# A change to a kernel

A Trainium2 kernel in raw Bass. Each change is traced through the code before it is run; then its result is given, and at the end why.

## The inputs

From the reference program:

~~~python
kernel_name = 'mk_adj_resnorm_d2_adj_r2_6af5ce'
_drawn_inputs = setup_inputs
def setup_inputs(seed: int=0):
    np.random.seed(seed)
    _w = jnp.asarray
    def _rec_inputs():
        import jax
        import jax.numpy as jnp
        _gk = jax.random.key(seed)
        x = -0.000929 + 1 * jax.random.normal(jax.random.fold_in(_gk, 1), (8, 2048, 64), jnp.float32)
        _a = jax.random.bernoulli(jax.random.fold_in(_gk, 2), 0.00390625, (8, 2048, 2048))
        _a = jnp.logical_or(_a, jnp.swapaxes(_a, -1, -2))
        _a = jnp.logical_or(_a, jnp.eye(2048, dtype=bool))
        _af = _a.astype(jnp.float32)
        _af = _af * jax.random.uniform(jax.random.fold_in(_gk, 3), (8, 2048, 2048), jnp.float32, 0.05, 1)
        adj = _af
        return (x, adj)
    x, adj = _rec_inputs()
    def _L0_gnn_setup():
        import jax, jax.numpy as jnp
        import numpy as np
        B, N, C, R = (4, 2048, 64, 16)
        EPS = 1e-12
        key = jax.random.key(seed)
        k_x, k_w, k_u = jax.random.split(key, 3)
        x = jax.random.normal(k_x, (B, N, C), dtype=jnp.float32)
        W = jax.random.uniform(k_w, (B, N, N), dtype=jnp.float32)
        U = 0.01 * jax.random.normal(k_u, (N, R), dtype=jnp.float32)
        w_scale = jnp.asarray(1.0, dtype=jnp.float32)
        return {'x': x, 'W': W, 'U': U, 'w_scale': w_scale}
    _L0_gnn_all = _L0_gnn_setup()
    _L0_gnn_in = {k: v for k, v in _L0_gnn_all.items() if k in ('U', 'w_scale')}
    del _L0_gnn_all
    def _L1_gnn_setup():
        import jax, jax.numpy as jnp
        import numpy as np
        B, N, F_IN, F_OUT = (128, 256, 64, 64)
        key = jax.random.key(seed)
        k1, k2, k3, k4 = jax.random.split(key, 4)
        stdv = 1.0 / np.sqrt(F_OUT)
        inp = jax.random.normal(k1, (B, N, F_IN), dtype=jnp.float32)
        adj = jax.random.uniform(k2, (B, N, N), dtype=jnp.float32)
        weight = jax.random.uniform(k3, (F_IN, F_OUT), minval=-stdv, maxval=stdv, dtype=jnp.float32)
        bias = jax.random.uniform(k4, (F_OUT,), minval=-stdv, maxval=stdv, dtype=jnp.float32)
        return {'input': inp, 'adj': adj, 'weight': weight, 'bias': bias}
    _L1_gnn_all = _L1_gnn_setup()
    _L1_gnn_in = {k: v for k, v in _L1_gnn_all.items() if k in ('weight', 'bias')}
    del _L1_gnn_all
    return {'x': x, 'adj': adj, 'L0_gnn_U': _L0_gnn_in['U'], 'L0_gnn_w_scale': _L0_gnn_in['w_scale'], 'L1_gnn_weight': _L1_gnn_in['weight'], 'L1_gnn_bias': _L1_gnn_in['bias']}
def setup_inputs(seed=0):
    import zlib
    import numpy as np
    out = dict(_drawn_inputs(seed))
    spreads = {}
    factors = {'L0_gnn_U': 64.0}
    for name, (base, spread) in spreads.items():
        noise = np.random.default_rng([zlib.crc32(name.encode()), seed]).standard_normal(out[name].shape)
        drawn = base * np.exp(spread * noise) if base else spread * noise
        out[name] = jnp.asarray(drawn.astype(out[name].dtype))
    for name, factor in factors.items():
        out[name] = (out[name] * factor).astype(out[name].dtype)
    return out
~~~

## The kernel

This version passes the check below.

~~~python
from contextlib import ExitStack
import concourse.bass as bass
from concourse import mybir
F32 = mybir.dt.float32
BF16 = mybir.dt.bfloat16
I32 = mybir.dt.int32
ALU = mybir.AluOpType
ACT = mybir.ActivationFunctionType
AX_X = mybir.AxisListType.X
P = 128
CHUNK = 4
CW = CHUNK * P
DEG_EPS = 1e-12
LN_EPS = 1e-5
LEFT_PARTS = (0, 0, 0, 1, 1, 1, 2, 2)
RIGHT_PARTS = (0, 1, 2, 0, 1, 2, 0, 1)
EARLY = 4
IN_MIX = 2
LEAD = 8
BEHIND = (2, 2, 2, 2, 2, 1, 1, 2, 2, 1, 1, 0)
BY_ONES = 2
FIRST = 4
IN_TURN = 3
SUMS_AHEAD = 7
KT = 8
Z_ORDER = (2, 3, 1, 0)
ROOT_GUESS = 0x5F3759DF
ROOT_ROUNDS = 3
ROOT_STEPS = 2 + 3 * ROOT_ROUNDS
DEG_STEPS = 3 + ROOT_STEPS
N0_STEPS = 8 + ROOT_STEPS
Y_READ = 1
N1_STEPS = 7 + ROOT_STEPS
def build_chunks(T):
    return [(j, g, list(range(CHUNK * g, min(CHUNK * g + CHUNK, j + 1)))) for j in range(T) for g in range(j // CHUNK + 1)]
def diagonal(i):
    return ("diagonal", i, list(range(i + 1, CHUNK * (i // CHUNK) + CHUNK)))
def above(g, i):
    return ("above", i, list(range(CHUNK * g, CHUNK * g + CHUNK)))
def mix_plan():
    def diagonals(i):
        return ("turn", [[diagonal(i), diagonal(i + 2)], [diagonal(i + 1), diagonal(i + 5)],
                         [diagonal(i + 4), diagonal(i + 6)]])
    def turn(*units):
        return ("turn", [[above(g, i)] for g, i in units])
    return [diagonals(0),
            ("rows", 0, [8, 9, 10]),
            ("weight",), turn((1, 0), (1, 1), (1, 2)), ("turn_out",),
            ("rows", 0, [11, 12, 13, 4]),
            turn((1, 3), (2, 0), (3, 0)),
            ("rows", 0, [5, 6, 7, 14]),
            turn((2, 1), (3, 1), (2, 2)),
            ("rows", 0, [0, 1, 2, 3, 15]),
            ("rows", 1, [0]),
            diagonals(8),
            ("turn_y",),
            ("rows", 1, [1]),
            turn((3, 2), (2, 3), (3, 3)),
            ("rows", 1, [12, 2]),
            turn((2, 4), (3, 4), (2, 5)),
            ("rows", 1, [13, 3]),
            turn((3, 5), (2, 6), (3, 6)),
            ("rows", 1, [14, 4]),
            turn((2, 7), (3, 7), (3, 8)),
            ("rows", 1, [5, 6]),
            turn((3, 9), (3, 10), (3, 11)),
            ("rows", 1, [7]), ("piece", 0), ("rows", 1, [8]), ("piece", 1),
            ("build", [0, 1, 2], [0, 1]),
            ("rows", 1, [9, 10]),
            ("build", [3], [2, 3]),
            ("rows", 1, [11, 15])]
def chunk_groups(chunks):
    return [list(range(c, c + 3)) for c in range(FIRST, len(chunks), 3)]
def window_plan(T, chunks):
    n = IN_MIX + LEAD
    groups = chunk_groups(chunks)
    plan = [("piece", IN_MIX), ("turn", 0)] + [("piece", k) for k in range(IN_MIX + 1, n)]
    for group, behind in zip(groups, BEHIND):
        plan += [("chunk", c) for c in group] + [("gate", c) for c in group]
        for _ in range(behind):
            plan.append(("piece", n))
            n += 1
    return plan, n
def graph_layers(nc, x, adj, u, w_scale, weight, bias, out):
    B, N, C = x.shape
    R = u.shape[1]
    T = N // P
    G = T // CHUNK
    chunks = build_chunks(T)
    NCH = len(chunks)
    plan_of_mix = mix_plan()
    entries = [entry for step in plan_of_mix if step[0] == "turn" for entry in step[1]]
    units = [unit for entry in entries for unit in entry]
    fulls = [unit for unit in units if unit[0] == "above"]
    NE, NU, NF = len(entries), len(units), len(fulls)
    done_by = [sum(len(entry) for entry in entries[:e + 1]) for e in range(NE)]
    unit_at = {(unit[1], unit[2][0] // CHUNK): n for n, unit in enumerate(units)}
    tile_at = {(unit[1], unit[2][0] // CHUNK): n for n, unit in enumerate(fulls)}
    PHASES = G // 2
    HALF = T // PHASES
    spread_order = list(range(EARLY, HALF)) + [0] + list(range(HALF, T)) + list(range(1, EARLY))
    next_order = [row for row in spread_order if row >= EARLY]
    pieces = [(m, h) for m in spread_order for h in range(G // 2)]
    NP = len(pieces)
    ONES_FROM = T - BY_ONES
    SUMMED = sum(1 for j, g, _ in chunks if 0 < j < ONES_FROM and CHUNK * g < j)
    first_of_row = {}
    for c, (j, _, _) in enumerate(chunks):
        first_of_row.setdefault(j, c)
    adj_rows = adj.rearrange("b (r p) n -> b r p n", p=P)
    x_tiles = x.rearrange("b (t p) c -> b p t c", p=P)
    out_tiles = out.rearrange("b (t p) c -> b p t c", p=P)
    def place(row, par):
        return row if row >= EARLY or par == 0 else T + row
    def loads(row, b, t, n):
        again = row // HALF + 1
        return 16 * ((1 + again) * (b if row >= EARLY else t) + (1 if n == 1 else 1 + again))
    with ExitStack() as ctx:
        def sb(name, shape, dt=F32):
            return ctx.enter_context(nc.sbuf_tensor(name, shape, dt))
        def pb(name, shape, dt=F32):
            return ctx.enter_context(nc.psum_tensor(name, shape, dt))
        def sem(name):
            return ctx.enter_context(nc.semaphore(name))
        rows = sb("rows", [P, T + EARLY, N])
        xs = sb("xs", [P, 2, T, C])
        shared = sb("shared", [P, N])
        z = shared[:, 0:T * C].rearrange("p (t c) -> p t c", c=C)
        u_left = sb("u_left", [P, N], BF16)
        u_right = sb("u_right", [P, N], BF16)
        kt_more = sb("kt_more", [P, KT - 2, CW])
        kt = [shared[:, T * C:T * C + CW], shared[:, T * C + CW:T * C + 2 * CW]] + [kt_more[:, k, :] for k in range(KT - 2)]
        yt = sb("yt", [P, 2, CW])
        ut = sb("ut", [P, G // 2, CW])
        sums = sb("sums", [P, CW])
        square = sb("square", [P, T, C])
        part = square[:, HALF:2 * HALF]
        ident = sb("ident", [P, P])
        ident_b = sb("ident_b", [P, P], BF16)
        ones = sb("ones", [P, 32])
        weight2 = sb("weight2", [P, P])
        bias_b = sb("bias_b", [P, 1, C])
        scale_b = sb("scale_b", [P, 1])
        row_sums = sb("row_sums", [P, T, G])
        row_sum = sb("row_sum", [P, T])
        deg = sb("deg", [P, T])
        deg_fix = sb("deg_fix", [P, T])
        d = sb("d", [P, T])
        d_out = sb("d_out", [P, T])
        n0_mean = sb("n0_mean", [P, HALF])
        n0_var = sb("n0_var", [P, HALF])
        n0_fix = sb("n0_fix", [P, HALF])
        n0_inv = sb("n0_inv", [P, HALF])
        n1_mean = sb("n1_mean", [P, T])
        n1_var = sb("n1_var", [P, T])
        n1_fix = sb("n1_fix", [P, T])
        n1_inv = sb("n1_inv", [P, T])
        zero = sb("zero", [P, 1])
        warm = sb("warm", [P, 1])
        ps_a = pb("ps_a", [P, 2, CW])
        ps_t = pb("ps_t", [P, 2, CW])
        ps_o = pb("ps_o", [P, 2, CW])
        ps_c = pb("ps_c", [P, CW])
        ps_v = pb("ps_v", [P, CW])
        u_in = rows[:, T + 2, 0:T * R].rearrange("p (t r) -> p t r", r=R)
        u_rest = rows[:, T + 2, 512:512 + T * R].rearrange("p (t r) -> p t r", r=R)
        u_rest2 = rows[:, T + 2, 1024:1024 + T * R].rearrange("p (t r) -> p t r", r=R)
        u_part = rows[:, T + 2, 1536:1536 + 3 * T * R // 2].bitcast(BF16).rearrange("p (s t r) -> p s t r", s=3, r=R)
        u_stack = rows[:, T + 3, :].bitcast(BF16).rearrange("p (e t s r) -> p e t s r", e=2, t=T, r=R)
        adj_in = [sem(f"adj_in{r}") for r in range(T + EARLY)]
        square_in = [sem(f"square_in{g}") for g in range(G)]
        zero_set = sem("zero_set")
        x_in = [sem("x_in0"), sem("x_in1")]
        u_in_done = sem("u_in_done")
        const_in = sem("const_in")
        ident_0 = sem("ident_0")
        ident_1 = sem("ident_1")
        weight_zero = sem("weight_zero")
        const_set = sem("const_set")
        u_split = sem("u_split")
        left_stacked = sem("left_stacked")
        u_turned = sem("u_turned")
        u_ready = sem("u_ready")
        gate_ready = sem("gate_ready")
        gate_done = sem("gate_done")
        flip_ready = sem("flip_ready")
        sum_done = sem("sum_done")
        acc_step = sem("acc_step")
        sums_zero = sem("sums_zero")
        k_done = sem("k_done")
        col_ready = sem("col_ready")
        col_out = sem("col_out")
        col_turned = sem("col_turned")
        deg_step = sem("deg_step")
        z_ready = sem("z_ready")
        scale_done = sem("scale_done")
        kt_ready = sem("kt_ready")
        kt_done = sem("kt_done")
        kt_used = sem("kt_used")
        y_ready = sem("y_ready")
        y_out = sem("y_out")
        y_turned = sem("y_turned")
        n0_step = sem("n0_step")
        x1_ready = sem("x1_ready")
        row_used = sem("row_used")
        u_out = sem("u_out")
        half_spread = sem("half_spread")
        o_ready = sem("o_ready")
        o_out = sem("o_out")
        f_ready = sem("f_ready")
        n1_step = sem("n1_step")
        n1_read = sem("n1_read")
        out_ready = sem("out_ready")
        stored = sem("stored")
        def by_node(a):
            return a.rearrange("q (p t) -> q p t", t=T)
        turn_banks = [ps_t[:, 0, :], ps_t[:, 1, :], ps_c[:, :]]
        def gate_bank(c):
            if c < FIRST:
                return (ps_a[:, 0, :], ps_v[:, :])[c % 2]
            return (ps_a[:, 0, :], ps_a[:, 1, :], ps_v[:, :])[(c - FIRST) % 3]
        def by_tile(ps, half):
            return ps[:, half, :].bitcast(BF16).rearrange("q (t p) -> q p t", t=T // 2)
        block = ctx.enter_context(nc.Block())
        @block.sync
        def _(sp):
            def load_row(b, t, par, row):
                sp.dma_start(rows[:, place(row, par), :], adj_rows[b, row]).then_inc(adj_in[place(row, par)], 16)
            def store(b, par):
                sp.wait_ge(out_ready, b + 1)
                sp.dma_start(out_tiles[b], xs[:, par]).then_inc(stored, 16)
            def behind_the_mix(b, t, par, spread_before=True, last=False):
                if not last:
                    if spread_before:
                        sp.wait_ge(row_used, T * b)
                    else:
                        sp.wait_ge(u_ready, 4)
                    for row in range(EARLY):
                        load_row(b + 1, t + par, 1 - par, row)
                if spread_before:
                    store(b - 1, 1 - par)
                sp.wait_ge(y_ready, PHASES * b + 1)
                for row in range(CHUNK, HALF):
                    load_again(b, par, row, 0, HALF)
                for row in range(CHUNK):
                    load_again(b, par, row, 0, CHUNK)
                for g in (2, 3):
                    sp.wait_ge(kt_ready, NE * b + last_turned(g, HALF))
                    for row in range(CHUNK * g, CHUNK * g + CHUNK):
                        load_again(b, par, row, 0, HALF)
                if not last:
                    load_next(b, t, par, 0)
                sp.wait_ge(y_ready, PHASES * b + PHASES)
                for k, row in enumerate(range(HALF, T, 2)):
                    for near in (row, row + 1):
                        load_again(b, par, near, HALF, CHUNK * (near // CHUNK + 1))
                    if not last and k < IN_TURN:
                        load_next(b, t, par, 1 + k)
            def last_turned(g, before):
                return 1 + max(e for e, entry in enumerate(entries) for _, i, cols in entry
                               if i < before and cols[0] // CHUNK == g)
            def load_again(b, par, row, lo, hi):
                sp.dma_start(rows[:, place(row, par), lo * P:hi * P], adj_rows[b, row][:, lo * P:hi * P]).then_inc(
                    adj_in[place(row, par)], 16)
            def load_next(b, t, par, n):
                row = next_order[n]
                sp.wait_ge(row_used, T * b + spread_order.index(row) + 1)
                load_row(b + 1, t + par, 1 - par, row)
            def behind_the_spread(b, t, par, spread_before=True):
                for n in range(1 + IN_TURN, T - EARLY):
                    load_next(b, t, par, n)
                if spread_before:
                    sp.wait_ge(stored, 16 * b)
                sp.dma_start(xs[:, 1 - par], x_tiles[b + 1]).then_inc(x_in[1 - par], 16)
            sp.dma_start(u_in, u.rearrange("(p t) r -> p t r", p=P)).then_inc(u_in_done, 16)
            for g in range(G):
                for row in range(CHUNK * g):
                    sp.dma_start(rows[:, row, g * CW:(g + 1) * CW],
                                 adj_rows[0, row][:, g * CW:(g + 1) * CW]).then_inc(square_in[g], 16)
                for row in range(CHUNK * g, CHUNK * g + CHUNK):
                    load_again(0, 0, row, 0, CHUNK * (g + 1))
            sp.wait_ge(weight_zero, 1)
            for q in range(2):
                half = slice(C * q, C * q + C)
                sp.dma_start(weight2[half, half], weight).then_inc(const_in, 16)
            sp.dma_start(bias_b[:, 0, :], bias.partition_broadcast(P)).then_inc(const_in, 16)
            sp.dma_start(scale_b[:, :], w_scale.partition_broadcast(P)).then_inc(const_in, 16)
            sp.dma_start(xs[:, 0], x_tiles[0]).then_inc(x_in[0], 16)
            behind_the_mix(0, 0, 0, spread_before=False)
            behind_the_spread(0, 0, 0, spread_before=False)
            for t in range(B // 2 - 1):
                behind_the_mix(2 * t + 1, t, 1)
                behind_the_spread(2 * t + 1, t, 1)
                behind_the_mix(2 * t + 2, t + 1, 0)
                behind_the_spread(2 * t + 2, t + 1, 0)
            behind_the_mix(B - 1, B // 2 - 1, 1, last=True)
            for h in range(G // 2):
                tiles = slice(h * T // 2, (h + 1) * T // 2)
                sp.wait_ge(out_ready, B + h)
                sp.dma_start(out_tiles[B - 1][:, tiles], xs[:, 0, tiles]).then_inc(stored, 16)
            sp.wait_ge(stored, 16 * (B + 1))
        @block.gpsimd
        def _(pool):
            pool.memset(ident[:, :], 0.0).then_inc(ident_0, 1)
            pool.memset(shared[:, :], 0.0).then_inc(sums_zero, 1)
            pool.wait_ge(ident_0, 1)
            pool.affine_select(out=ident[:, :], in_=ident[:, :], compare_op=ALU.not_equal, fill=1.0, base=0,
                               pattern=[[-1, P]], channel_multiplier=1).then_inc(ident_1, 1)
            def column_sums(b, par):
                base = SUMMED * b
                pool.wait_ge(sums_zero, b + 1)
                n = 0
                for c, (j, g, blocks) in enumerate(chunks):
                    w = P * len([i for i in blocks if i < j])
                    if j >= ONES_FROM or not w:
                        continue
                    pool.wait_ge(k_done, NCH * b + c + 1)
                    if n:
                        pool.wait_ge(acc_step, base + n)
                    acc = shared[:, g * CW:g * CW + w]
                    pool.tensor_tensor(acc, acc, rows[:, place(j, par), g * CW:g * CW + w], ALU.add).then_inc(acc_step, 1)
                    n += 1
            column_sums(0, 0)
            column_sums(1, 1)
            for t in range(B // 2 - 1):
                column_sums(2 * t + 2, 0)
                column_sums(2 * t + 3, 1)
        @block.tensor
        def _(pe):
            def build_chunk(b, t, par, c):
                j, g, blocks = chunks[c]
                w = P * len(blocks)
                bank = turn_banks[c % 3]
                if b == 0 and j % CHUNK == 0 and j and g == 0:
                    pe.wait_ge(square_in[j // CHUNK], 16 * j)
                if first_of_row[j] == c:
                    pe.wait_ge(adj_in[place(j, par)], loads(j, b, t, 1))
                if c >= 3:
                    pe.wait_ge(sum_done, NCH * b + c - 2)
                elif b > 0:
                    pe.wait_ge(kt_done, NU * (b - 1) + done_by[NE - 3 + c])
                for k, i in enumerate(blocks):
                    last = pe.transpose(bank[:, k * P:(k + 1) * P],
                                        rows[:, place(i, par), j * P:(j + 1) * P], ident[:, :])
                last.then_inc(flip_ready, 1)
            def gate_chunk(b, c):
                j, g, blocks = chunks[c]
                w = P * len(blocks)
                if c in (2, 3, 4):
                    pe.wait_ge(k_done, NCH * b + c - 1)
                elif c >= 6:
                    pe.wait_ge(k_done, NCH * b + c - 2)
                if b > 0:
                    if c == 0:
                        pe.wait_ge(y_out, PHASES * (b - 1) + 1)
                    elif c == 1:
                        pe.wait_ge(n0_step, N0_STEPS * PHASES * (b - 1) + Y_READ)
                    elif c == 5:
                        pe.wait_ge(y_out, PHASES * b)
                    elif c == 6:
                        pe.wait_ge(n0_step, N0_STEPS * (PHASES * b - 1) + Y_READ)
                pe.matmul(gate_bank(c)[:, 0:w], u_left[:, j * P:(j + 1) * P], u_right[:, g * CW:g * CW + w],
                          start=True, stop=True).then_inc(gate_ready, 1)
            def column_sums(b, par, j):
                if j == ONES_FROM:
                    pe.wait_ge(acc_step, SUMMED * (b + 1))
                    pe.wait_ge(sum_done, NCH * (b + 1))
                    for g in range(G):
                        pe.matmul(ps_c[32 * g:32 * g + 32, :], ones[:, :], shared[:, g * CW:(g + 1) * CW],
                                  start=True, stop=False, skip_group_check=True)
                for g in range(G):
                    w = min(CW, (j - CHUNK * g) * P)
                    pe.wait_ge(k_done, NCH * b + first_of_row[j] + g + 1)
                    last = pe.matmul(ps_c[32 * g:32 * g + 32, 0:w], ones[:, :],
                                     rows[:, place(j, par), g * CW:g * CW + w],
                                     start=False, stop=(j == T - 1), skip_group_check=True)
                if j == T - 1:
                    last.then_inc(col_ready, 1)
            def turn_sums(b):
                pe.wait_ge(col_out, b + 1)
                pe.wait_ge(k_done, NCH * (b + 1))
                if b > 0:
                    pe.wait_ge(n0_step, N0_STEPS * PHASES * b)
                for k in range(CHUNK):
                    last = pe.transpose(ps_v[:, k * P:(k + 1) * P], sums[:, k * P:(k + 1) * P], ident[:, :])
                last.then_inc(col_turned, 1)
            def turn_k(b, par, e):
                if e < 2:
                    pe.wait_ge(k_done, NCH * b + NCH)
                elif e == 2:
                    pe.wait_ge(col_out, b + 1)
                else:
                    pe.wait_ge(kt_done, NU * b + done_by[e - 3])
                lane = 0
                for _, i, cols in entries[e]:
                    for j in cols:
                        last = pe.transpose(turn_banks[e % 3][:, lane * P:(lane + 1) * P],
                                            rows[:, place(j, par), i * P:(i + 1) * P], ident[:, :])
                        lane += 1
                last.then_inc(kt_ready, 1)
            def product(b, par, phase, i, first):
                if phase == 0:
                    pe.wait_ge(z_ready, G * b + Z_ORDER.index(i // CHUNK) + 1)
                for half in range(2):
                    g = 2 * phase + half
                    if (i, g) in unit_at:
                        pe.wait_ge(kt_done, NU * b + unit_at[i, g] + 1)
                    if (i, g) in tile_at:
                        moving = kt[tile_at[i, g] % KT][:, :]
                    else:
                        moving = rows[:, place(i, par), g * CW:(g + 1) * CW]
                    last = pe.matmul(ps_a[C * half:C * half + C, phase, :], z[:, i], moving,
                                     start=first, stop=True, skip_group_check=True)
                    if (i, g) in tile_at:
                        last.then_inc(kt_used, 1)
                return last
            def mix_batch(b, par, spread_before):
                e, began = len(plan_of_mix[0][1]), -1
                for step in plan_of_mix[1:]:
                    if step[0] == "turn":
                        for _ in step[1]:
                            turn_k(b, par, e)
                            e += 1
                    elif step[0] == "rows":
                        phase = step[1]
                        if began >= 0 and phase != began:
                            last.then_inc(y_ready, 1)
                        for i in step[2]:
                            last = product(b, par, phase, i, phase != began)
                            began = phase
                    elif step[0] == "turn_y":
                        turn_y(b, 0)
                    elif step[0] == "piece":
                        piece(b, b // 2, par, step[1])
                    elif step[0] == "build":
                        if b < B - 1:
                            for c in step[1]:
                                build_chunk(b + 1, b // 2 + par, 1 - par, c)
                            for c in step[2]:
                                gate_chunk(b + 1, c)
                    elif spread_before:
                        for h in range(G // 2):
                            (times_weight if step[0] == "weight" else turn_out)(b - 1, h)
                last.then_inc(y_ready, 1)
            def turn_y(b, phase):
                pe.wait_ge(y_out, PHASES * b + phase + 1)
                if phase == 0:
                    pe.wait_ge(scale_done, b + 1)
                else:
                    pe.wait_ge(n0_step, N0_STEPS * (PHASES * b + phase - 1) + Y_READ)
                    if b < B - 1:
                        pe.wait_ge(k_done, NCH * (b + 1) + FIRST)
                for k in range(CHUNK):
                    last = pe.transpose(ps_v[:, k * P:(k + 1) * P], yt[:, phase, k * P:(k + 1) * P], ident[:, :])
                last.then_inc(y_turned, 1)
            def piece(b, t, par, n):
                m, h = pieces[n]
                final = T - 1 if b == B - 1 else spread_order[-1]
                if n == 0 and b > 0:
                    pe.wait_ge(n1_read, 2 * b)
                if h == 0 or b == B - 1:
                    pe.wait_ge(x1_ready, PHASES * b + m // HALF + 1)
                    pe.wait_ge(adj_in[place(m, par)], loads(m, b, t, 2))
                for q in range(2):
                    g = 2 * h + q
                    last = pe.matmul(ps_o[C * q:C * q + C, h, :], xs[:, par, m, :],
                                     rows[:, place(m, par), g * CW:(g + 1) * CW],
                                     start=(m == spread_order[0]), stop=(m == final), skip_group_check=True)
                if b == B - 1 and m == final:
                    last.then_inc(half_spread, 1)
                elif h == G // 2 - 1:
                    last.then_inc(row_used, 1)
            def times_weight(b, h):
                pe.wait_ge(u_out, 2 * b + h + 1)
                pe.wait_ge(const_in, 64)
                pe.matmul(ps_o[:, h, :], weight2[:, :], ut[:, h, :], start=True, stop=True,
                          skip_group_check=True).then_inc(o_ready, 1)
            def turn_out(b, h):
                pe.wait_ge(o_out, 2 * b + h + 1)
                for k in range(CHUNK):
                    last = pe.transpose(ps_o[:, h, k * P:(k + 1) * P], ut[:, h, k * P:(k + 1) * P], ident[:, :])
                last.then_inc(f_ready, 1)
            plan, planned = window_plan(T, chunks)
            def window(b, t, par):
                for what, n in plan:
                    if what == "piece":
                        piece(b, t, par, n)
                    elif what == "turn":
                        turn_y(b, PHASES - 1)
                    elif what == "chunk":
                        build_chunk(b + 1, t + par, 1 - par, n)
                    else:
                        gate_chunk(b + 1, n)
                close_build(b + 1, 1 - par)
                for n in range(planned, NP):
                    piece(b, t, par, n)
            def close_build(b, par):
                for j in range(ONES_FROM, T):
                    column_sums(b, par, j)
                turn_k(b, par, 0)
                turn_k(b, par, 1)
                turn_sums(b)
                turn_k(b, par, 2)
            def turn_stack(e, ps):
                for half in range(2):
                    for tt in range(T // 2):
                        last = pe.transpose(ps[:, half, :].bitcast(BF16)[:, tt * P:(tt + 1) * P],
                                            u_stack[:, e, half * T // 2 + tt].rearrange("p s r -> p (s r)"), ident_b[:, :])
                    last.then_inc(u_turned, 1)
            pe.wait_ge(ident_1, 1)
            for c in range(3):
                build_chunk(0, 0, 0, c)
            pe.wait_ge(const_set, 3)
            pe.wait_ge(left_stacked, 3)
            turn_stack(0, ps_o)
            for c in range(3, 5):
                build_chunk(0, 0, 0, c)
            pe.wait_ge(u_split, 5 + 3)
            turn_stack(1, ps_a)
            for c in range(5, SUMS_AHEAD):
                build_chunk(0, 0, 0, c)
            pe.wait_ge(u_ready, 4)
            for c in range(SUMS_AHEAD):
                gate_chunk(0, c)
            for group in chunk_groups(chunks)[1:]:
                for c in group:
                    build_chunk(0, 0, 0, c)
                for c in group:
                    gate_chunk(0, c)
            close_build(0, 0)
            for b in range(B - 1):
                mix_batch(b, b % 2, b > 0)
                window(b, b // 2, b % 2)
            mix_batch(B - 1, 1, True)
            early = [n for n, (m, _) in enumerate(pieces) if m < HALF and n >= IN_MIX]
            late = [n for n, (m, _) in enumerate(pieces) if m >= HALF]
            order = [[n for n in some if pieces[n][1] == h] for some in (early, late) for h in range(G // 2)]
            for part, some in enumerate(order):
                for k, n in enumerate(some):
                    piece(B - 1, B // 2 - 1, 1, n)
                    if part == 0 and k == 1:
                        turn_y(B - 1, PHASES - 1)
                    if part == 3 and k == 1:
                        times_weight(B - 1, 0)
                    if part == 3 and k == 3:
                        turn_out(B - 1, 0)
            times_weight(B - 1, 1)
            turn_out(B - 1, 1)
        @block.scalar
        def _(act):
            def gate(b, c):
                j, g, blocks = chunks[c]
                w = P * len(blocks)
                act.wait_ge(gate_ready, NCH * b + c + 1)
                act.activation(gate_bank(c)[:, 0:w], gate_bank(c)[:, 0:w], ACT.Sigmoid).then_inc(gate_done, 1)
            def degrees(b):
                act.wait_ge(col_ready, b + 1)
                act.copy(sums[:, :], ps_c[:, :]).then_inc(col_out, 1)
            def spread_out(b):
                act.wait_ge(row_used, T * b + T)
                for h in range(G // 2):
                    act.copy(ut[:, h, :], ps_o[:, h, :]).then_inc(u_out, 1)
            def leave_out(b, h):
                act.wait_ge(o_ready, 2 * b + h + 1)
                act.copy(ut[:, h, :], ps_o[:, h, :]).then_inc(o_out, 1)
            def mix_batch(b, spread_before):
                def turn(e):
                    act.wait_ge(kt_ready, NE * b + e + 1)
                    lane = 0
                    for kind, i, cols in entries[e]:
                        w = len(cols) * P
                        if kind == "above":
                            f = tile_at[i, cols[0] // CHUNK]
                            if f >= KT:
                                act.wait_ge(kt_used, NF * b + f - KT + 1)
                            to = kt[f % KT][:, :]
                        else:
                            to = rows[:, place(i, b % 2), cols[0] * P:(cols[-1] + 1) * P]
                        act.copy(to, turn_banks[e % 3][:, lane:lane + w]).then_inc(kt_done, 1)
                        lane += w
                def leave(phase):
                    act.wait_ge(y_ready, PHASES * b + phase + 1)
                    act.copy(yt[:, phase, :], ps_a[:, phase, :]).then_inc(y_out, 1)
                e, left = 0, 0
                for step in plan_of_mix:
                    if step[0] == "turn":
                        for _ in step[1]:
                            turn(e)
                            e += 1
                    elif step[0] == "weight" and spread_before:
                        for h in range(G // 2):
                            leave_out(b - 1, h)
                    elif step[0] == "build" and b < B - 1:
                        for c in step[2]:
                            gate(b + 1, c)
                    elif step[0] == "rows" and step[1] != left:
                        leave(left)
                        left = step[1]
                leave(left)
            def clear_sums():
                act.copy(shared[:, :], zero[:, :].to_broadcast([P, N])).then_inc(sums_zero, 1)
            def build(b, first):
                if b > 0:
                    clear_sums()
                for c in range(first, NCH):
                    gate(b, c)
                degrees(b)
            act.wait_ge(zero_set, 1)
            act.activation(warm[:, :], zero[:, :], ACT.Sigmoid)
            for part in range(3):
                act.wait_ge(u_split, 2 * part + 1)
                slots = [s for s in range(len(LEFT_PARTS)) if LEFT_PARTS[s] == part]
                act.copy(u_stack[:, 0, :, slots[0]:slots[-1] + 1, :],
                         u_part[:, part].unsqueeze(2).to_broadcast([P, T, len(slots), R])).then_inc(left_stacked, 1)
            for half in range(2):
                act.wait_ge(u_turned, half + 1)
                act.copy(by_node(u_left[:, :])[:, :, half * T // 2:(half + 1) * T // 2], by_tile(ps_o, half)).then_inc(u_ready, 1)
            act.wait_ge(u_turned, 4)
            act.copy(by_node(u_right[:, :])[:, :, T // 2:T], by_tile(ps_a, 1)).then_inc(u_ready, 1)
            act.wait_ge(const_set, 3)
            build(0, 0)
            mix_batch(0, False)
            build(1, FIRST)
            spread_out(0)
            for t in range(B // 2 - 1):
                mix_batch(2 * t + 1, True)
                build(2 * t + 2, FIRST)
                spread_out(2 * t + 1)
                mix_batch(2 * t + 2, True)
                build(2 * t + 3, FIRST)
                spread_out(2 * t + 2)
            mix_batch(B - 1, True)
            for h in range(G // 2):
                act.wait_ge(half_spread, h + 1)
                act.copy(ut[:, h, :], ps_o[:, h, :]).then_inc(u_out, 1)
                leave_out(B - 1, h)
        @block.vector
        def _(dve):
            def inverse_root(link, inv, v, fix):
                bits = inv.bitcast(I32)
                link(dve.tensor_scalar(bits, v.bitcast(I32), 1, None, ALU.logical_shift_right))
                link(dve.tensor_scalar(bits, bits, -1, ROOT_GUESS, ALU.mult, ALU.add))
                for _ in range(ROOT_ROUNDS):
                    link(dve.scalar_tensor_tensor(fix, v, -0.5, inv, ALU.mult, ALU.mult))
                    link(dve.tensor_tensor(fix, fix, inv, ALU.mult))
                    link(dve.scalar_tensor_tensor(inv, fix, 1.5, inv, ALU.add, ALU.mult))
            def add(b, par, c):
                j, g, blocks = chunks[c]
                w = P * len(blocks)
                k = rows[:, place(j, par), g * CW:g * CW + w]
                dve.wait_ge(flip_ready, NCH * b + c + 1)
                dve.tensor_tensor(k, k, turn_banks[c % 3][:, 0:w], ALU.add).then_inc(sum_done, 1)
            def multiply(b, par, c):
                j, g, blocks = chunks[c]
                w = P * len(blocks)
                k = rows[:, place(j, par), g * CW:g * CW + w]
                dve.wait_ge(gate_done, NCH * b + c + 1)
                dve.wait_ge(sum_done, NCH * b + c + 1)
                dve.scalar_tensor_tensor(k, k, 1.0, gate_bank(c)[:, 0:w], ALU.mult, ALU.mult,
                                         accum_out=row_sums[:, j, g:g + 1]).then_inc(k_done, 1)
            def build_first(b, par):
                for some, ready in ([0, 1, 2], [0, 1]), ([3], [2, 3]):
                    for c in some:
                        add(b, par, c)
                    for c in ready:
                        multiply(b, par, c)
            def build(b, par, groups):
                for group in groups:
                    for c in group:
                        add(b, par, c)
                    for c in group:
                        multiply(b, par, c)
            def degrees(b, t, par):
                base = DEG_STEPS * b
                dve.wait_ge(k_done, NCH * b + NCH)
                dve.tensor_reduce(row_sum[:, :], row_sums[:, :, :], AX_X, ALU.add).then_inc(deg_step, 1)
                dve.wait_ge(deg_step, base + 1)
                dve.wait_ge(col_turned, b + 1)
                col = ps_v[:, :].rearrange("p (k g r) -> p g k r", k=CHUNK, r=32)[:, :, :, 0]
                dve.tensor_tensor(deg[:, :].rearrange("p (g k) -> p g k", k=CHUNK),
                                  row_sum[:, :].rearrange("p (g k) -> p g k", k=CHUNK), col, ALU.add).then_inc(deg_step, 1)
                dve.wait_ge(deg_step, base + 2)
                dve.tensor_scalar(deg[:, :], deg[:, :], 0.5, DEG_EPS, ALU.mult, ALU.max).then_inc(deg_step, 1)
                dve.wait_ge(deg_step, base + 3)
                step = [3]
                def link(ins):
                    step[0] += 1
                    ins.then_inc(deg_step, 1)
                    dve.wait_ge(deg_step, base + step[0])
                inverse_root(link, d[:, :], deg[:, :], deg_fix[:, :])
                dve.wait_ge(x_in[par], 16 * t + 16)
                for g in Z_ORDER:
                    s = slice(CHUNK * g, CHUNK * g + CHUNK)
                    dve.tensor_tensor(z[:, s, :], xs[:, par, s, :],
                                      d[:, s].unsqueeze(2).to_broadcast([P, CHUNK, C]), ALU.mult).then_inc(z_ready, 1)
                dve.wait_ge(const_in, 64)
                dve.tensor_scalar(d_out[:, :], d[:, :], scale_b[:, 0:1], 0.5, ALU.mult, ALU.mult).then_inc(scale_done, 1)
                dve.wait_ge(scale_done, b + 1)
            def norm0(b, par, phase):
                base = N0_STEPS * (PHASES * b + phase)
                step = [0]
                def link(ins):
                    step[0] += 1
                    ins.then_inc(n0_step, 1)
                    dve.wait_ge(n0_step, base + step[0])
                s = slice(HALF * phase, HALF * phase + HALF)
                xv = xs[:, par, s, :]
                by_half = xv.rearrange("p (h k) c -> p h k c", h=2)
                y = ps_v[:, :].rearrange("p (k h c) -> p h k c", k=CHUNK, h=2)
                dv = d_out[:, s].rearrange("p (h k) -> p h k", h=2).unsqueeze(3).to_broadcast([P, 2, CHUNK, C])
                sq = square[:, 0:HALF]
                dve.wait_ge(y_turned, PHASES * b + phase + 1)
                link(dve.tensor_tensor(part.rearrange("p (h k) c -> p h k c", h=2), y, dv, ALU.mult))
                link(dve.tensor_tensor(xv, xv, part, ALU.add))
                link(dve.tensor_reduce(n0_mean[:, :], xv, AX_X, ALU.add))
                link(dve.tensor_scalar(n0_mean[:, :], n0_mean[:, :], 1.0 / C, None, ALU.mult))
                link(dve.tensor_tensor(xv, xv, n0_mean[:, :].unsqueeze(2).to_broadcast([P, HALF, C]), ALU.subtract))
                link(dve.tensor_tensor(sq, xv, xv, ALU.mult))
                link(dve.tensor_reduce(n0_var[:, :], sq, AX_X, ALU.add))
                link(dve.tensor_scalar(n0_var[:, :], n0_var[:, :], 1.0 / C, LN_EPS, ALU.mult, ALU.add))
                inverse_root(link, n0_inv[:, :], n0_var[:, :], n0_fix[:, :])
                dve.tensor_tensor(xv, xv, n0_inv[:, :].unsqueeze(2).to_broadcast([P, HALF, C]),
                                  ALU.mult).then_inc(x1_ready, 1)
                dve.wait_ge(x1_ready, PHASES * b + phase + 1)
            def norm1_first(b, par, h, to):
                dve.wait_ge(f_ready, 2 * b + h + 1)
                x1, s = [xs[:, v, h * T // 2:(h + 1) * T // 2, :].rearrange("p (q k) c -> p k q c", k=CHUNK)
                         for v in (par, to)]
                f = ps_o[:, h, :].rearrange("p (k q c) -> p k q c", k=CHUNK, c=C)
                dve.tensor_tensor(s, x1, f, ALU.add).then_inc(n1_read, 1)
                dve.wait_ge(n1_read, 2 * b + h + 1)
            def norm1(run, par, tiles):
                step = [0]
                size = tiles.stop - tiles.start
                def link(ins):
                    step[0] += 1
                    ins.then_inc(n1_step, 1)
                    dve.wait_ge(n1_step, N1_STEPS * run + step[0])
                xv = xs[:, par, tiles]
                mean, var, sq = n1_mean[:, tiles], n1_var[:, tiles], square[:, tiles]
                link(dve.tensor_tensor(xv, xv, bias_b[:, :, :].to_broadcast([P, size, C]), ALU.add))
                link(dve.tensor_reduce(mean, xv, AX_X, ALU.add))
                link(dve.tensor_scalar(mean, mean, 1.0 / C, None, ALU.mult))
                link(dve.tensor_tensor(xv, xv, mean.unsqueeze(2).to_broadcast([P, size, C]), ALU.subtract))
                link(dve.tensor_tensor(sq, xv, xv, ALU.mult))
                link(dve.tensor_reduce(var, sq, AX_X, ALU.add))
                link(dve.tensor_scalar(var, var, 1.0 / C, LN_EPS, ALU.mult, ALU.add))
                inv = n1_inv[:, tiles]
                inverse_root(link, inv, var, n1_fix[:, tiles])
                dve.tensor_tensor(xv, xv, inv.unsqueeze(2).to_broadcast([P, size, C]),
                                  ALU.mult).then_inc(out_ready, 1)
            def mix_batch(b, par, spread_before):
                if spread_before:
                    for h in range(G // 2):
                        norm1_first(b - 1, 1 - par, h, 1 - par)
                    norm1(b - 1, 1 - par, slice(0, T))
                norm0(b, par, 0)
                if b < B - 1:
                    build_first(b + 1, 1 - par)
                norm0(b, par, 1)
            dve.memset(zero[:, :], 0.0).then_inc(zero_set, 1)
            dve.memset(weight2[:, :], 0.0).then_inc(weight_zero, 1)
            dve.memset(ones[:, :], 1.0).then_inc(const_set, 1)
            dve.memset(row_sums[:, :, :], 0.0).then_inc(const_set, 1)
            dve.wait_ge(ident_1, 1)
            dve.tensor_copy(ident_b[:, :], ident[:, :]).then_inc(const_set, 1)
            dve.wait_ge(const_set, 3)
            split = [0]
            def link(ins):
                split[0] += 1
                ins.then_inc(u_split, 1)
                dve.wait_ge(u_split, split[0])
            dve.wait_ge(u_in_done, 16)
            link(dve.tensor_copy(u_part[:, 0], u_in))
            link(dve.tensor_tensor(u_rest, u_in, u_part[:, 0], ALU.subtract))
            link(dve.tensor_copy(u_part[:, 1], u_rest))
            link(dve.tensor_tensor(u_rest2, u_rest, u_part[:, 1], ALU.subtract))
            link(dve.tensor_copy(u_part[:, 2], u_rest2))
            for lo in range(0, len(RIGHT_PARTS), 3):
                hi = min(lo + 3, len(RIGHT_PARTS))
                link(dve.tensor_copy(u_stack[:, 1, :, lo:hi, :],
                                     u_part[:, 0:hi - lo].rearrange("p s t r -> p t s r")))
            for c in range(5):
                add(0, 0, c)
            dve.wait_ge(u_turned, 3)
            dve.tensor_copy(by_node(u_right[:, :])[:, :, 0:T // 2], by_tile(ps_a, 0)).then_inc(u_ready, 1)
            for c in range(5, SUMS_AHEAD):
                add(0, 0, c)
            for c in range(SUMS_AHEAD):
                multiply(0, 0, c)
            build(0, 0, chunk_groups(chunks)[1:])
            degrees(0, 0, 0)
            mix_batch(0, 0, False)
            build(1, 1, chunk_groups(chunks))
            degrees(1, 0, 1)
            for t in range(B // 2 - 1):
                mix_batch(2 * t + 1, 1, True)
                build(2 * t + 2, 0, chunk_groups(chunks))
                degrees(2 * t + 2, t + 1, 0)
                mix_batch(2 * t + 2, 0, True)
                build(2 * t + 3, 1, chunk_groups(chunks))
                degrees(2 * t + 3, t + 1, 1)
            mix_batch(B - 1, 1, True)
            dve.wait_ge(stored, 16 * (B - 1))
            for h in range(G // 2):
                tiles = slice(h * T // 2, (h + 1) * T // 2)
                norm1_first(B - 1, 1, h, 0)
                norm1(B - 1 + h, 0, tiles)
_INS = ["x", "adj", "L0_gnn_U", "L0_gnn_w_scale", "L1_gnn_weight", "L1_gnn_bias"]
def kernel(**inputs):
    import numpy as _np
    import concourse.bacc as _bacc
    from concourse import mybir as _mybir
    from concourse.bass_utils import run_bass_kernel_spmd as _run
    nc = _bacc.Bacc("TRN2", target_bir_lowering=False, num_devices=1, dynamic_dma_scratch_size=2048)
    arrays, args = {}, []
    for name in _INS:
        a = _np.ascontiguousarray(inputs[name])
        if a.ndim == 0:
            a = a.reshape(1)
        arrays[f"in_{name}"] = a
        args.append(nc.dram_tensor(f"in_{name}", a.shape, _mybir.dt.from_np(a.dtype), kind="ExternalInput").ap())
    out = nc.dram_tensor("out", inputs["x"].shape, F32, kind="ExternalOutput").ap()
    graph_layers(nc, *args, out)
    r = _run(nc, [arrays], core_ids=[0])
    return r.results[0]["out"]
~~~

## The check

Each version is built for the chip and then run in the instruction-level simulator with its race detector on. The run must end, and the outputs must be finite and agree with the reference within bounds. A version can fail by a data race, a semaphore race, a deadlock, NaN or inf, wrong values, a read of memory that it has not written, or a refusal by the build. The simulator fills memory that was never written with NaN and refuses most reads of bytes that still belong to an earlier tile. The race detector takes semaphore waits and drains, with what follows from them, as order. Queue order serves between TensorE's matmuls and transposes, except in the row-tile case below; on another engine it does not order a compute instruction's write after an earlier compute instruction's read, whatever the distance. It also counts as data races, when nothing orders them, two engines on one PSUM bank and 32-partition quadrant, reads included; two matmuls from different row tiles of one tiling mode into one bank and quadrant; and two Pool instructions in which different Q7 cores both read or both write the same 16 partitions, the cores being counted from each operand's start partition. A wait on an engine's compute instruction covers its earlier compute instructions. Most reads of SBUF or PSUM bytes last written under another tensor's name are refused, padding included.

## Change 1, to the kernel above

~~~diff
--- before.py
+++ after.py
@@ -22,6 +22,7 @@
 FIRST = 4
 IN_TURN = 3
 SUMS_AHEAD = 7
+ON_TENSOR = (10, 13, 16, 19, 22, 25, 26, 28, 29, 34, 37)
 KT = 8
 Z_ORDER = (2, 3, 1, 0)
 ROOT_GUESS = 0x5F3759DF
@@ -104,6 +105,9 @@
     NP = len(pieces)
     ONES_FROM = T - BY_ONES
     SUMMED = sum(1 for j, g, _ in chunks if 0 < j < ONES_FROM and CHUNK * g < j)
+    BY_HAND = NCH - len(ON_TENSOR)
+    def sums_by(b, c):
+        return sum(1 for k in range(c + 1) if k not in ON_TENSOR) if b == 0 else BY_HAND + NCH * (b - 1) + c + 1
     first_of_row = {}
     for c, (j, _, _) in enumerate(chunks):
         first_of_row.setdefault(j, c)
@@ -335,13 +339,19 @@
                     pe.wait_ge(square_in[j // CHUNK], 16 * j)
                 if first_of_row[j] == c:
                     pe.wait_ge(adj_in[place(j, par)], loads(j, b, t, 1))
-                if c >= 3:
-                    pe.wait_ge(sum_done, NCH * b + c - 2)
+                summed = b == 0 and c in ON_TENSOR
+                if b == 0 and c - 3 in ON_TENSOR:
+                    pe.wait_ge(k_done, c - 2)
+                elif c >= 3:
+                    pe.wait_ge(sum_done, sums_by(b, c - 3))
                 elif b > 0:
                     pe.wait_ge(kt_done, NU * (b - 1) + done_by[NE - 3 + c])
                 for k, i in enumerate(blocks):
                     last = pe.transpose(bank[:, k * P:(k + 1) * P],
                                         rows[:, place(i, par), j * P:(j + 1) * P], ident[:, :])
+                if summed:
+                    last = pe.matmul(bank[:, 0:w], ident[:, :], rows[:, place(j, par), g * CW:g * CW + w],
+                                     start=False, stop=True, skip_group_check=True)
                 last.then_inc(flip_ready, 1)
             def gate_chunk(b, c):
                 j, g, blocks = chunks[c]
@@ -364,7 +374,7 @@
             def column_sums(b, par, j):
                 if j == ONES_FROM:
                     pe.wait_ge(acc_step, SUMMED * (b + 1))
-                    pe.wait_ge(sum_done, NCH * (b + 1))
+                    pe.wait_ge(sum_done, sums_by(b, NCH - 1))
                     for g in range(G):
                         pe.matmul(ps_c[32 * g:32 * g + 32, :], ones[:, :], shared[:, g * CW:(g + 1) * CW],
                                   start=True, stop=False, skip_group_check=True)
@@ -552,7 +562,13 @@
                 j, g, blocks = chunks[c]
                 w = P * len(blocks)
                 act.wait_ge(gate_ready, NCH * b + c + 1)
-                act.activation(gate_bank(c)[:, 0:w], gate_bank(c)[:, 0:w], ACT.Sigmoid).then_inc(gate_done, 1)
+                to = gate_bank(c)[:, 0:w]
+                if b == 0 and c in ON_TENSOR:
+                    n = ON_TENSOR.index(c)
+                    if n >= KT - 2:
+                        act.wait_ge(k_done, ON_TENSOR[n - KT + 2] + 1)
+                    to = kt[2 + n % (KT - 2)][:, 0:w]
+                act.activation(to, gate_bank(c)[:, 0:w], ACT.Sigmoid).then_inc(gate_done, 1)
             def degrees(b):
                 act.wait_ge(col_ready, b + 1)
                 act.copy(sums[:, :], ps_c[:, :]).then_inc(col_out, 1)
@@ -645,6 +661,8 @@
                     link(dve.tensor_tensor(fix, fix, inv, ALU.mult))
                     link(dve.scalar_tensor_tensor(inv, fix, 1.5, inv, ALU.add, ALU.mult))
             def add(b, par, c):
+                if b == 0 and c in ON_TENSOR:
+                    return
                 j, g, blocks = chunks[c]
                 w = P * len(blocks)
                 k = rows[:, place(j, par), g * CW:g * CW + w]
@@ -655,8 +673,13 @@
                 w = P * len(blocks)
                 k = rows[:, place(j, par), g * CW:g * CW + w]
                 dve.wait_ge(gate_done, NCH * b + c + 1)
-                dve.wait_ge(sum_done, NCH * b + c + 1)
-                dve.scalar_tensor_tensor(k, k, 1.0, gate_bank(c)[:, 0:w], ALU.mult, ALU.mult,
+                left, gate = k, gate_bank(c)[:, 0:w]
+                if b == 0 and c in ON_TENSOR:
+                    left, gate = turn_banks[c % 3][:, 0:w], kt[2 + ON_TENSOR.index(c) % (KT - 2)][:, 0:w]
+                    dve.wait_ge(flip_ready, c + 1)
+                else:
+                    dve.wait_ge(sum_done, sums_by(b, c))
+                dve.scalar_tensor_tensor(k, left, 1.0, gate, ALU.mult, ALU.mult,
                                          accum_out=row_sums[:, j, g:g + 1]).then_inc(k_done, 1)
             def build_first(b, par):
                 for some, ready in ([0, 1, 2], [0, 1]), ([3], [2, 3]):
~~~

### Trace

1. The hunks in order.
   - `ON_TENSOR` is a new tuple of 11 chunk numbers.
   - `BY_HAND` and `sums_by` recount `sum_done`.
   - `build_chunk` changes its bank-reuse wait (`k_done` or `sum_done`). It also adds an identity matmul with `start=False` from `rows` into `turn_banks[c % 3]`.
   - `column_sums` on TensorE waits on the recounted `sum_done`.
   - `gate` on ScalarE writes the sigmoid to `kt[2 + n % 6]` for these chunks.
   - `add` returns early for them.
   - `multiply` reads the turn bank and the `kt` tile, and writes `k` in `rows`.

2. Chunk numbering with T = 16: j = 0..3 own c = 0..3, j = 4..7 own 4..11, j = 8..11 own 12..23, j = 12..15 own 24..39, so NCH = 40. The listed chunks are 10 (j 7, g 0), 13, 16, 19, 22 (j 8..11, g 1), 25 and 26 (j 12, g 1 and 2), 28 and 29 (j 13, g 0 and 1), 34 (j 14, g 2) and 37 (j 15, g 1). Each has four blocks and w = 512, and none contains its diagonal block. `BY_HAND` is 29.

3. Do the counts of `sum_done` agree? In batch 0, `sums_by(0, c)` counts only the chunks that `add` increments, and `add` runs in ascending c. In batch 1 it gives 29 + c + 1, and batch 0 left exactly 29. The closing wait is 29 for b = 0 and 69 for b = 1. The counts agree.

4. Can a turn bank be overwritten early? Build 13 waits for `k_done` 11, and chunk 10's multiply is the eleventh increment. Build 14 waits for `sums_by(0, 11)` = 11, which chunk 11's add supplies. Build 29 follows 26 and waits for `k_done` 27. Build 32 follows 29 and waits for 30. At the end, `ps_c` was last used by chunk 38, whose add is covered by the wait for 29. Chunk 37 sits in `ps_t[:, 1, :]`, and `turn_k` with e < 2 waits for `k_done` 40. Bank reuse is ordered.

5. Does the new wait close a cycle? TensorE issues build 10, 11, 12 and gates 10, 11, 12 before build 13, so multiply 10 has both of its inputs. Each c - 3 lies in the previous group of three. ScalarE's wait at n = 6 (c = 26) asks for `k_done` 11, which is several groups back. At n = 10 (c = 37) it asks for `ON_TENSOR[4] + 1` = 23. No cycle appears.

6. Is the `kt` reuse ordered? Tiles 2..7 are in `kt_more`, away from the `shared` columns that Pool sums into. Each is written by ScalarE before its multiply, which waits on `gate_done`. Reuse waits for the multiply six entries earlier. Later `turn` copies wait on `kt_ready`, behind TensorE's wait for all `k_done`. That closes the WAR against VectorE.

7. Gate banks: for a listed chunk ScalarE reads the bank and VectorE no longer does. The next matmul into it waits for `k_done` c - 2, i.e. the multiply of c - 3, which itself waited for the gate; after chunk 37 it comes behind `turn_k`'s wait for `k_done` 40. This holds.

8. Is the new multiply legal? `scalar_tensor_tensor` takes one tensor from PSUM (`left`) and one from SBUF (`gate`), and writes SBUF. The Trainium skill's PSUM page allows at most one PSUM tensor input on VectorE, so the form is allowed. Its write of `k` comes after `flip_ready` c + 1, now posted by the identity matmul that reads `k`. Row j was loaded before the row's first chunk. Pool and the ones matmuls wait on `k_done`.

9. What does the bank hold when the identity matmul runs? For c = 10 the bank is `ps_t[:, 1, :]`. The lines
   `for k, i in enumerate(blocks):` / `last = pe.transpose(bank[:, k * P:(k + 1) * P], ...)`
   issue four fp32 transposes at columns 0..127, 128..255, 256..383 and 384..511. Then
   `pe.matmul(bank[:, 0:w], ident[:, :], rows[...], start=False, ...)`
   covers columns 0..511. The intended result is transpose plus row block, so the has-written bits must be set on all 512 columns.

10. Are they set? `pe.transpose` takes no start argument here. The passing code reuses the banks repeatedly, with bits left by earlier fp32 transposes, and gets plain transposes. A transpose that accumulated without opening a group would add stale data, so each one evidently opens its own group. The Trainium skill's PSUM page states that a first matmul clears the bits over the whole 2 KiB bank for the quadrants written and then sets them only for its own columns. It accepts four packed transposes all flagged as first precisely because nothing accumulates afterwards. Here something does accumulate.

11. Running it: transpose 0 sets columns 0..127. Transpose 1 clears all 512 and sets 128..255. Transpose 2 leaves only 256..383 set. Transpose 3 leaves only 384..511 set. The identity matmul adds in columns 384..511 and overwrites columns 0..383 with the row block alone. Blocks 0, 1 and 2 of chunk 10 therefore lose their transposed term. Chunk 13 (i = 4..7) keeps it only for i = 7, and chunk 37 likewise. In all, 33 of the 136 block pairs of batch 0 are wrong.

12. Does that reach the output? `multiply` forms `left * gate` from that bank, so `k`, `row_sums` and the column sums are too small in these blocks. Off the diagonal the two directions carry separate uniform weights on a symmetric pattern, so the missing term is comparable with the one kept. Degrees, the mix through `z` and the first layer's result shift for batch 0. Every value stays finite, since degrees are still positive from the nonnegative entries. Batches 1..7 use the old path.

13. Weighing: waits, counts, tiles and operand forms hold on every schedule traced. The one fault is in the written bits and is deterministic, because TensorE writes PSUM in issue order. It raises no error and leaves no NaN. The remaining doubt is whether the builder's transpose clears the whole bank's bits, since its flags are not printed. The forecast is finite wrong values in batch 0.

Verdict before the run: it gives wrong values (chance of passing: 27 in 100).

### Result

The version passed the check.

## Why change 1 passed

A near version failed with a data race:

~~~text
PsumBankConflict: PSUM bank conflict (core 0): DVE READ(ps_c) and the earlier PE WRITE(ps_c) both use PSUM bank 6, partitions 0-31, and nothing orders them: the earlier instruction is PE instruction #229 and engine DVE is only synchronized with PE instructions through #219.
Prior Instruction I-1573 :  PE Matmult wait:S[k_done]>=37 out=[dt.float32@ps_c_set:[[512, 32], [1, 512]]] in=[dt.float32@rows_set+30720:[[40960, 128], [1, 512]], dt.float32@ones_set:[[32, 128], [1, 32]]] start_tensor_calc=False stop_tensor_calc=True tile_size=(128, 32) tile_position=(0, 0) 
[cut]
~~~

From that version to this one:

~~~diff
--- before.py
+++ after.py
@@ -23,5 +23,5 @@
 IN_TURN = 3
 SUMS_AHEAD = 7
-ON_TENSOR = (10, 13, 16, 19, 22, 25, 26, 28, 29, 34, 37, 38)
+ON_TENSOR = (10, 13, 16, 19, 22, 25, 26, 28, 29, 34, 37)
 KT = 8
 Z_ORDER = (2, 3, 1, 0)
~~~

The tightest place is the end of batch 0's build, where `ps_c` turns from a turn bank into the column-sum bank. Chunk 38 is its last turn (38 % 3 = 2). With 38 outside `ON_TENSOR`, `add` reads `ps_c` and increments `sum_done`. TensorE's `pe.wait_ge(sum_done, sums_by(b, NCH - 1))`, here 29, therefore follows that read before any ones matmul writes the bank.

The near version lists 38. `add` skips it, the wait drops to 28, and the later `multiply` reads `ps_c`, signalled only by `k_done` 39. The named matmul waits for `k_done` 37 and reads `rows_set+30720`. That is row 15 (15 × 2048) with g = 0, so it can write partitions 0-31 before the read. The deciding rule, that two engines on one bank and quadrant need an order, comes from the message and the PSUM page. The page reports an error and wrong data on trn2; this kernel was not run on a chip.

The sum `transpose + row` also needs the written bits on all 512 columns at the `start=False` matmul. The pass, within bounds, does not by itself show that the simulator had them set there. Whether a chip leaves them set after four transposes is not run, and the printed lines do not show the transpose's flags.

The trace in hindsight. The forecast of step 13 went wrong. Step 10 says of `pe.transpose` that "each one evidently opens its own group", inferred from the passing code getting clean transposes.

The PSUM page states the whole-bank clear for transposes of 1- and 2-byte elements, and for matmuls with the first flag. For an fp32 transpose it says only that it set the bit on its own outputs. These banks are fp32, and the clear in step 11 rests on the first flag, which is not printed. The 33 wrong block pairs and step 12's altered degrees rest on that clear. Step 13 admitted that the flags are not printed but kept the forecast.

Step 4 was right: it found that chunk 38 is the last turn in `ps_c` and that its add is covered by the wait for 29. That is the line the near version undoes. The counts of 29, 69, 11 and 23 hold on recount.

To carry over. When an operation moves from an early reader of a PSUM bank to a later one, check that the wait before the bank's next owner counts the later read, above all for the last chunk in that bank. Do not carry the whole-bank clear stated for 1- and 2-byte transposes over to fp32 ones without knowing their flags.
